# A change to a kernel

A Trainium2 kernel in raw Bass. Each change is traced through the code before it is run; then its result is given, and at the end why.

## The inputs

From the reference program:

~~~python
kernel_name = 'mk_gnn_preln_d2_gnn_r8_27dfb2'
~~~

The reference program's inputs, by name, type and shape:

~~~text
x: float32 [6250, 512]
src: int32 [100000]
dst: int32 [100000]
L0_gnn_W_src: float32 [512, 512]
L0_gnn_b_src: float32 [512]
L0_gnn_W_dst: float32 [512, 512]
L0_gnn_b_dst: float32 [512]
L0_gnn_W_val: float32 [512, 512]
L0_gnn_b_val: float32 [512]
L0_gnn_attn_l: float32 [8, 64]
L0_gnn_attn_r: float32 [8, 64]
L1_gnn_W1: float32 [512, 512]
L1_gnn_b1: float32 [512]
L1_gnn_W2: float32 [512, 512]
L1_gnn_b2: float32 [512]
~~~

## The kernel

This version passes the check below. Parts that the changes do not touch are left out, as marked.

~~~python
import numpy as np
import concourse.bass as bass
from concourse import mybir
from contextlib import ExitStack
F32 = mybir.dt.float32
BF16 = mybir.dt.bfloat16
F16 = mybir.dt.float16
I32 = mybir.dt.int32
ALU = mybir.AluOpType
ACT = mybir.ActivationFunctionType
AX = mybir.AxisListType
ds = bass.ds
P = 128
N, E, D, H = 6250, 100000, 512, 8
F = D // H
KC = D // P
TILES = -(-N // P)
NP = TILES * P
LAST = N - (TILES - 1) * P
J = -(-E // P)
EP = J * P
SLOTS = 8
BANKS = 4
AW = D + H
class Cut:
    def __init__(self, chunks):
        self.chunks = chunks
        self.edges = chunks * P
        self.groups = EP // self.edges
        self.slots = SLOTS // chunks
        unroll = 2 * self.slots
        self.steps = -(-(self.groups + TILES - 1) // unroll) * unroll
        self.blocks = -(-self.steps // P)
GAT, GCN = Cut(2), Cut(1)
UNITS = J // 2
RING = {2: 4, 1: 8}
GE = GAT.edges
GROUPS = GAT.groups
SP = GAT.steps
XL = 8
OS = 8
EARLY_X1 = 20
IDX = 24
PER_IDX = IDX // 2
GPAD = -(-J // IDX) * IDX
LAG = 2
OFFS = 8
MSGS = 3
PAIRS = 3
WB = 12
JB = 17
HB = J // JB
EB = 13
EL_BATCHES = 22
PCOLS = J - EL_BATCHES * EB
PB = -(-PCOLS // P)
Q = 4
ZW = 184
KT = 4
NA = -(-TILES // KT)
EARLY = 6
V1 = 28
HB1 = TILES // 2
HT = 4
ER_LOAD = 104
SB = 7
BIG = 1e38
EPS = 1e-5
SLOPE = 0.2
class Step:
    def __init__(self, k, j, count, inner, turn=None):
        self.k, self.j, self.count, self.inner, self.turn = k, j, count, inner, turn
    def live(self, lag=0):
        return self.inner or 0 <= self.k - lag < self.count
    def past(self, n, lag=0):
        return self.inner or self.k - lag >= n
def pipelined(eng, count, unroll, lag, body, tail=0):
    lo = -(-(lag + unroll) // unroll) * unroll
    hi = lo + (count - tail - lo) // unroll * unroll
    for k in range(lo):
        body(Step(k, k % unroll, count, False, k // unroll))
    if hi > lo:
        with eng.Fori(0, (hi - lo) // unroll) as i:
            for j in range(unroll):
                body(Step(i * unroll + (lo + j), j, count, True, i + lo // unroll))
    for k in range(max(lo, hi), count + lag):
        body(Step(k, k % unroll, count, False, k // unroll))
def build(nc, x, src, dst, W_src, b_src, W_dst, b_dst, W_val, b_val, attn_l, attn_r, W1, b1, W2, b2, out):
    ctx = ExitStack()
    with ctx:
        def sb(name, shape, dt=F32):
            return ctx.enter_context(nc.sbuf_tensor(name, shape, dt))
        def ps(name, shape):
            return ctx.enter_context(nc.psum_tensor(name, shape, F32))
        def sem(name):
            return ctx.enter_context(nc.semaphore(name))
        def dram(name, shape, dt=F32):
            return nc.dram_tensor(name, shape, dt, kind="Internal").ap()
        src_rows = dram("src_rows", [GROUPS, GE], I32)
        dst_rows = dram("dst_rows", [GROUPS, GE], I32)
        el_tab = dram("el_tab", [NP, H])
        er_tab = dram("er_tab", [EP + NP, H])
# ... lines 103 to 106 left out
        low_tab = dram("low_tab", [PB * P, P], F16)
# ... lines 108 to 113 left out
        edge = sb("edge", [P, 2 * J * H])
# ... lines 115 to 117 left out
        ident = sb("ident", [P, P])
# ... lines 119 to 139 left out
        src_flat = sb("src_flat", [P, GCN.steps], I32)
        need_i = [sb(f"need_i{c.chunks}", [P, c.blocks], I32) for c in (GAT, GCN)]
        slotcol_i = [sb(f"slotcol_i{c.chunks}", [P, c.blocks], I32) for c in (GAT, GCN)]
        ends_row = sb("ends_row", [1, UNITS + 1], I32)
        src_group = sb("src_group", [P, GPAD], I32)
        ndrel = [sb(f"ndrel{c.chunks}", [P, c.steps * c.chunks]) for c in (GAT, GCN)]
        slot_i = [sb(f"slot_i{c.chunks}", [1, 8 + c.blocks * P], I32) for c in (GAT, GCN)]
        hist = sb("hist", [P, TILES])
        dinv = sb("dinv", [P, TILES])
        ind = sb("ind", [P, TILES])
        small = sb("small", [P, 8, TILES])
        er_idx = sb("er_idx", [P, TILES], I32)
        el_idx = sb("el_idx", [P, 2, EB], I32)
        el_rows = sb("el_rows", [P, 2, EB * H])
        zeros = el_rows[:, :, :].rearrange("p b n -> p (b n)")[:, 0:ZW]
        sc_rows = sb("sc_rows", [P, SB, H])
        sc_idx = sb("sc_idx", [P, SB], I32)
        row_idx = sb("row_idx", [P, 2, IDX], I32)
        slot_row = [src_flat[0:1, 0:GAT.steps], src_flat[0:1, 0:GCN.steps]]
        need_row = [src_flat[0:1, GAT.steps:GAT.steps + GAT.steps // 2],
                    ndrel[0][0:1, 0:GCN.steps // 2].bitcast(I32)]
        edgecols_i = sb("edgecols_i", [P, 2], I32)
        edgecols = sb("edgecols", [P, 2])
        stepcols = [sb(f"stepcols{c.chunks}", [P, 6, c.blocks]) for c in (GAT, GCN)]
        tail_st = sb("tail_st", [P, 2, H])
        carry = sb("carry", [P, H])
        el = edge[:, 0:J * H].rearrange("p (j h) -> p j h", h=H)
# ... lines 167 to 173 left out
        eler = eler_hots[:, :].rearrange("p (t q) -> p t q", q=2 * H)
# ... lines 175 to 184 left out
        def x1_early(t):
            return early_x1[:, t, :] if t < 8 else rows[:, t - 8, :] if t < 16 else wmat[:, t - 16, 0:D]
        class Region:
            def __init__(self, ap):
                self.ap, self.at = ap, 0
            def __call__(self, n):
                self.at += n
                assert self.at <= self.ap.shape[1]
                return self.ap[:, self.at - n:self.at]
# ... lines 194 to 212 left out
        low_f = part(J)
# ... lines 214 to 231 left out
        ringed = part.at
        halves = [slice(half * (J // 2), (half + 1) * (J // 2)) for half in range(2)]
        b_i = [part(c.blocks * 2 * c.edges).bitcast(I32).rearrange("p (b s e) -> p b s e", b=c.blocks, s=2)
               for c in (GAT, GCN)]
        b_f = part(2 * 2 * GE).rearrange("p (b s e) -> p b s e", b=2, s=2)
        src_far = part(Q * P).bitcast(F16).rearrange("p (b n) -> p b n", b=2)
        el_parts = part(3 * NA * KT * H // 2).bitcast(BF16).rearrange("p (s k h a) -> p s k h a", s=3, k=KT, h=H)
        el_rest = part(TILES * H).rearrange("p (t h) -> p t h", h=H)
        low_T = part(PB * P // 2).bitcast(F16).rearrange("p (b n) -> p b n", n=P)
        def ht_out(slot):
            return rows[:, (4, 5, 0, 1)[slot], :]
        def acc(t):
            return big[:, ds(t * AW, D)]
        def first(t):
            return big[:, ds(t * D, D)]
        mm = [ps("mm0", [P, D]), ps("mm1", [P, D])]
        tr = [ps("tr0", [P, D]), ps("tr1", [P, D])]
        sm = [ps("sm0", [P, D]), ps("sm1", [P, D])]
        hist_ps = ps("hist_ps", [P, D])
        misc = ps("misc", [P, D])
        sum_ps, half_ps = mm + tr, sm + [hist_ps, misc]
# ... lines 253 to 258 left out
        dve_setup, folded = sem("dve_setup"), sem("folded")
        x_in = [sem(f"x_in{c}") for c in range(TILES // XL + 1)]
        stat_set, ln_set, std_set, h_set, h_turned, hT_set, eler_set, eler_sum = map(sem, (
            "stat_set", "ln_set", "std_set", "h_set", "h_turned", "hT_set", "eler_set", "eler_sum"))
        ht_in = x_in[0:HT]
        far_dist, far_set = sem("far_dist"), sem("far_set")
        el_kept, er_zeroed, wval_in, v_sum, v_set, step_of_set = map(sem, (
            "el_kept", "er_zeroed", "wval_in", "v_sum", "v_set", "step_of_set"))
        v_kept = [sem("v_kept0"), sem("v_kept1")]
        el_in = [sem("el_in0"), sem("el_in1")]
        srcdst_in = [sem("srcdst_in0"), sem("srcdst_in1")]
        er_scattered, er_in, w_kept, el_idx_set, sc_idx_set = map(sem, (
            "er_scattered", "er_in", "w_kept", "el_idx_set", "sc_idx_set"))
        el_placed = sem("el_placed")
        w_in = [sem(f"w_in{k}") for k in range(GAT.blocks)]
        dve_prep, pe_prep, hot_set, hot_used, std_deg, er_idx_set, w_exp = map(sem, (
            "dve_prep", "pe_prep", "hot_set", "hot_used", "std_deg", "er_idx_set", "w_exp"))
        w_turned, w_placed, big_zeroed = map(sem, ("w_turned", "w_placed", "big_zeroed"))
        low_kept, src_hot_set, el_summed, a_hot_set, el_masked, el_picked = map(sem, (
            "low_kept", "src_hot_set", "el_summed", "a_hot_set", "el_masked", "el_picked"))
        low_in = [sem(f"low_in{b}") for b in range(4)]
        ht_kept, low_before = low_in, [16 * len(range(n, TILES, HT)) for n in range(HT)]
        gcn_rows_in = [sem(f"gcn_rows_in{u}") for u in range(RING[1])]
# ... lines 282 to 304 left out
                hT_set=sem(f"{n}_hT_set"), summed=sem(f"{n}_summed"), tab_set=sem(f"{n}_tab_set"),
                seeded=sem(f"{n}_seeded"), kept=[sem(f"{n}_kept0"), sem(f"{n}_kept1")]))
        b_in = [sem("b1_in"), sem("b2_in")]
        y_set, out_set = sem("y_set"), sem("out_set")
        x1_in = x_in + [sem(f"x1_in{n}") for n in range(len(x_in), OS)]
        x1_before = [16 + low_before[n] if n < HT else 16 if n < len(x_in) else 0 for n in range(OS)]
        x1_early_in, out_kept = sem("x1_early_in"), sem("out_kept")
        def slot_total(t, par, per=16):
            return (t - par) * (per // 2) + per
        def all_kept(eng, pair, per=16):
            eng.wait_ge(pair[0], per * ((TILES + 1) // 2))
            eng.wait_ge(pair[1], per * (TILES // 2))
        waits_passed = {eng: sem(f"waits_passed_{eng}") for eng in ("pool", "dve")}
        def wait_alone(name, eng, which, value):
            eng.wait_ge(which, value)
            eng.sem_inc(waits_passed[name], 1)
        def on_all(vec):
            return vec.rearrange("(a n) -> a n", a=1).broadcast_to([P, D])
        block = ctx.enter_context(nc.Block())
# ... lines 324 to 326 left out
        def _(dve):
            def did(ins):
                prep[0] += 1
                ins.then_inc(dve_prep, 1)
                dve.wait_ge(dve_prep, prep[0])
            def issue(ins):
                prep[0] += 1
                ins.then_inc(dve_prep, 1)
            def settle():
                dve.wait_ge(dve_prep, prep[0])
            def turned():
                pe_steps[0] += 1
                dve.wait_ge(pe_prep, pe_steps[0])
# ... lines 340 to 344 left out
            for n, c in enumerate((GAT, GCN)):
                dve.wait_ge(firsts_in[n], 32)
                G = c.groups
# ... lines 348 to 437 left out
            def histogram(b, par, begun):
                if begun:
                    dve.wait_ge(hot_used, b - 1)
                dve.tensor_tensor(hot_low[:, par, :, :],
                                  low_f[:, ds(b * JB, JB)].unsqueeze(2).to_broadcast([P, JB, P]),
                                  iota[:, :].unsqueeze(1).to_broadcast([P, JB, P]), ALU.is_equal).then_inc(hot_set, 1)
                dve.tensor_tensor(hot_blk[:, par, :, :],
                                  blk_f[:, ds(b * JB, JB)].unsqueeze(2).to_broadcast([P, JB, TILES]),
                                  iota[:, 0:TILES].unsqueeze(1).to_broadcast([P, JB, TILES]),
                                  ALU.is_equal).then_inc(hot_set, 1)
            def first_layer(s):
                if s.live() and s.j % 2 == 1:
                    histogram(s.turn * 2 + s.j // 2, s.j // 2 % 2, s.inner or s.k >= 4)
                if s.live(2):
                    t, par = s.k - 2, s.j % 2
                    dve.wait_ge(eler_sum, t + 1)
                    dve.tensor_tensor(eler[:, t, :], mm[par][:, 0:2 * H], blr[:, :], ALU.add).then_inc(eler_set, 1)
            pipelined(dve, TILES, 4, 2, first_layer)
            pipelined(dve, HB - HB1, 2, 0, lambda s: histogram(s.k + HB1, s.j, True))
# ... lines 457 to 466 left out
            did(dve.scalar_tensor_tensor(small[:, 5, :], hist[:, :], 0.0, small[:, 3, :], ALU.is_gt, ALU.mult))
            dve.tensor_tensor(er_idx[:, :], small[:, 5, :], small[:, 0, :], ALU.add).then_inc(er_idx_set, 1)
            did(dve.tensor_scalar(ind[:, :], hist[:, :], 0.0, None, ALU.is_gt))
            dve.wait_ge(h_set, TILES)
# ... lines 471 to 477 left out
            whole = TILES // KT
            def split(at, to):
                as_is = lambda ap: ap[:, 0:whole * KT, :].rearrange("p (a k) h -> p a k h", k=KT)
                parts = el_parts[:, at, :, :, :]
                return ((parts[:, :, :, 0:whole].rearrange("p k h a -> p a k h"), as_is(to)),
                        (parts[:, 0, :, whole], to[:, whole * KT, :]))
            did(dve.memset(el_parts[:, :, 1:, :, whole:], 0.0))
            for part, left in enumerate((eler[:, :, 0:H], el_rest, el_rest)):
                for to, value in split(part, left):
                    issue(dve.tensor_copy(to, value))
                settle()
                if part < 2:
                    for (to, value), (_, rest) in zip(split(part, left), split(part, el_rest)):
                        issue(dve.tensor_tensor(rest, value, to, ALU.subtract))
                    settle()
            marks["parts"] = prep[0]
            turned()
            did(dve.tensor_copy(low_T[:, 0:PB, :], misc[:, 0:PB * P].rearrange("p (b n) -> p b n", n=P)))
            marks["low_T"] = prep[0]
            blocks = [(n, c, b) for n, c in enumerate((GAT, GCN)) for b in range(c.blocks)]
            def to_turn(i):
                n, c, b = blocks[i]
                if b == 0:
                    if n == 1:
                        dve.wait_ge(chunks_in, 32)
                    dve.wait_ge(srcdst_in[n], 16 * c.blocks)
                half = b_f[:, i % 2, :, 0:c.edges]
                if n == 1:
                    issue(dve.tensor_copy(half[:, 0, :], b_i[n][:, b, 0, :]))
                issue(dve.tensor_scalar(half[:, 1, :], b_i[n][:, b, 1, :], tile0[n][:, b:b + 1], -1.0,
                                        ALU.subtract, ALU.mult))
                marks[f"block{i}"] = prep[0]
# ... lines 510 to 551 left out
            pipelined(dve, PCOLS // Q, 4, 3, pick)
            dve.wait_ge(el_picked, PCOLS // Q)
            dve.wait_ge(borders_in, 32)
            did(dve.tensor_copy(edgecols[:, :], edgecols_i[:, :]))
# ... lines 556 to 563 left out
            def carries(local, is_max, back):
# ... lines 565 to 585 left out
                did(dve.tensor_copy(carry[:, :], misc[:, 2 * P:2 * P + H]))
            dve.wait_ge(er_in, 16)
            def er_local(h):
                issue(dve.tensor_tensor_scan(top[:, :, h], cont[:, 0:J], er[:, :, h], 0.0, ALU.mult, ALU.add))
# ... lines 590 to 593 left out
            marks["er"] = prep[0]
            def scores(at):
                did(dve.tensor_tensor(el[:, at, :], el[:, at, :], er[:, at, :], ALU.add))
                did(dve.scalar_tensor_tensor(el[:, at, :], el[:, at, :], SLOPE, el[:, at, :], ALU.mult, ALU.max))
            early, late = slice(0, PCOLS), slice(PCOLS, J)
            scores(early)
            for h in range(H):
                issue(dve.tensor_tensor_scan(top[:, early, h], pen[:, early], el[:, early, h], -BIG, ALU.add, ALU.max))
            settle()
            dve.wait_ge(el_placed, EL_BATCHES)
            scores(late)
            def top_local(h):
                issue(dve.tensor_tensor_scan(top[:, late, h], pen[:, late], el[:, late, h], top[:, PCOLS - 1, h:h + 1],
                                             ALU.add, ALU.max))
            carries(top_local, True, False)
            for h in range(H):
                issue(dve.scalar_tensor_tensor(top[:, :, h], pen_head, carry[:, h:h + 1], top[:, :, h], ALU.add, ALU.max))
            settle()
            marks["top"] = prep[0]
            def back_local(h):
                issue(dve.tensor_tensor_scan(top[:, ::-1, h], pen[:, 1:J + 1][:, ::-1], top[:, ::-1, h], -BIG,
                                             ALU.add, ALU.max))
# ... lines 616 to 626 left out
            did(dve.memset(big[:, scanned:ringed], 0.0))
            dve.wait_ge(w_kept, 32)
            for b in range(GAT.blocks):
                n_w = min(P, SP - b * P)
# ... lines 631 to 636 left out
            def load_offs(a, k):
                return nc.values_load_multi_w_load_instructions(
                    a["slot"][0:1, ds(k, OFFS)], engines=(mybir.EngineType.DVE,), min_val=0,
                    max_val=(TILES - 1) * AW, skip_runtime_bounds_check_because="clamped when the table is made")[1]
# ... lines 641 to 674 left out
                def step(s):
                    if s.j % OFFS == 0:
                        offs[0] = load_offs(a, s.k)
                    if s.live(LAG):
                        w, bank = s.k - LAG, (s.j - LAG) % BANKS
                        dve.wait_ge(a["step_sum"], w + 1)
                        if s.past(1, LAG):
                            dve.wait_ge(a["acc_added"], w)
                        o = offs[0][s.j % OFFS]
                        dve.tensor_tensor(big[:, ds(o, D)], big[:, ds(o, D)], sum_ps[bank][:, :], ALU.add).then_inc(a["acc_added"], 1)
# ... lines 685 to 688 left out
            def bank_out(m, s, lag):
                if s.live(lag):
                    t, par = s.k - lag, (s.j - lag) % 2
                    dve.wait_ge(m["turned"], t + 1)
                    if s.past(2, lag):
                        dve.wait_ge(m["summed"], t - 1)
                    dve.tensor_copy(rows[:, 4 + par, :], tr[par][:, :]).then_inc(m["hT_set"], 1)
# ... lines 696 to 736 left out
            def between(s):
                if s.live():
                    t = s.k
                    dve.scalar_tensor_tensor(acc(t), acc(t), dinv[:, ds(t, 1)], bias[:, :],
                                             ALU.mult, ALU.add).then_inc(mids[1]["y_set"], 1)
                bank_out(mids[1], s, 2)
# ... lines 743 to 747 left out
            def finish(s, base, x1):
                if s.live():
                    t = s.k + base
                    dve.scalar_tensor_tensor(acc(t), acc(t), dinv[:, ds(t, 1)], bias[:, :],
                                             ALU.mult, ALU.add).then_inc(y_set, 1)
                if s.live(1):
                    t = s.k - 1 + base
                    dve.wait_ge(y_set, t + 1)
                    dve.scalar_tensor_tensor(acc(t), acc(t), 0.0, x1(s.k - 1, (s.j - 1) % OS),
                                             ALU.max, ALU.add).then_inc(out_set, 1)
            dve.wait_ge(x1_early_in, 16 * EARLY_X1)
            pipelined(dve, EARLY_X1, OS, 1, lambda s: finish(s, 0, lambda k, slot: x1_early(k)))
            def loaded(k, slot):
                dve.wait_ge(x1_in[slot], (k - slot) * (16 // OS) + (16 + x1_before[slot]))
                return gcn_ring[:, slot, :]
            pipelined(dve, TILES - EARLY_X1, OS, 1, lambda s: finish(s, EARLY_X1, loaded))
        @block.sync
        def _(sp):
# ... lines 766 to 776 left out
            def load_firsts(n, c):
                by_group = dst_line.rearrange("(g e) -> g e", e=c.edges)
                with nc.allow_non_contiguous_dma(reason="first and last dst of every group"):
                    for s in range(2):
                        sp.dma_start(g_i[n][s], by_group[:, s * (c.edges - 1):s * (c.edges - 1) + 1].rearrange(
                            "g e -> e g")).then_inc(firsts_in[n], 16)
# ... lines 783 to 797 left out
            sp.dma_start(first(TILES - 1)[0:LAST, :], x[(TILES - 1) * P:N, :]).then_inc(x_in[TILES // XL], 16)
            sp.dma_start(src_flat[:, 0:J], src_rows.rearrange("g e -> (g e)").rearrange("(p j) -> p j", j=J)).then_inc(edges_in, 16)
            sp.wait_ge(folded, 10)
            sp.dma_start(wmat[:, :, 0:D], W_val.rearrange("(k p) n -> p k n", p=P)).then_inc(wval_in, 16)
# ... lines 802 to 812 left out
            sp.dma_start(er_tab[0:EP, :].rearrange("(p j) h -> p (j h)", j=J).rearrange("p (r n) -> p r n", n=ZW),
                         zeros.unsqueeze(1).to_broadcast([P, J * H // ZW, ZW])).then_inc(er_zeroed, 16)
            def keep_ht(s):
                t = s.k
                sp.wait_ge(hT_set, t + 1)
                sp.dma_start(ht_tab[ds(t, 1), :, :].rearrange("a p n -> p (a n)"), ht_out(s.j)).then_inc(ht_kept[s.j], 16)
# ... lines 819 to 821 left out
            whole = GCN.groups // P
            sp.dma_start(b_i[1][:, 0:whole, 0, :], src_chunks[0:whole * P, :].rearrange(
                "(b p) e -> p b e", p=P)).then_inc(chunks_in, 16)
            sp.dma_start(b_i[1][0:GCN.groups - whole * P, whole, 0, :], src_chunks[whole * P:, :]).then_inc(chunks_in, 16)
            sp.wait_ge(eler_set, TILES)
            sp.dma_start(el_tab.rearrange("(t p) h -> p t h", p=P), eler[:, :, 0:H]).then_inc(el_kept, 16)
            for n in range(HT):
                sp.wait_ge(ht_kept[n], 16 * len(range(n, TILES, HT)))
            sp.wait_ge(dve_prep, marks["low_T"])
            sp.dma_start(low_tab.rearrange("(b r) n -> r b n", r=P), low_T[:, :, :]).then_inc(low_kept, 16)
            sp.wait_ge(low_kept, 16)
            def load_tabs(n):
                steps = (GAT, GCN)[n].steps
                sp.wait_ge(ends_kept, 32)
                sp.wait_ge(tabs_kept, 64)
                sp.dma_start(ends_row[:, 0:UNITS], ends_tab[n]).then_inc(tabs_in, 16)
                sp.dma_start(slot_row[n], slot_tab[n].rearrange("b p -> (b p)")[0:steps].rearrange(
                    "(a n) -> a n", a=1)).then_inc(tabs_in, 16)
                with nc.allow_non_contiguous_dma(reason="the count of every second step"):
                    sp.dma_start(need_row[n], need_tab[n].rearrange("b p -> (b p)")[0:steps].rearrange(
                        "(a n two) -> a n two", a=1, two=2)[:, :, 1]).then_inc(tabs_in, 16)
            def load_idx(at, b):
                sp.dma_start(row_idx[:, b, :], src_group[:, ds(at, IDX)]).then_inc(idx_in[b], 16)
            def relay(a, done):
                units, freed, free = a["units"], a["freed"], [None]
                def step(s):
                    g, u = s.k, s.j % units
                    sp.wait_ge(a["rows_in"][u], (g - u) * (32 // units) + (32 + a["rows_before"][u]))
                    sp.sem_inc(a["rows_ready"], 1)
                    if s.j % PER_IDX == 0 and (s.inner or g + PER_IDX < UNITS):
# ... lines 852 to 859 left out
                    if s.past(freed):
                        sp.wait_ge(done, free[0][s.j % 4])
                        sp.sem_inc(a["slot_free"], 1)
                pipelined(sp, UNITS, 2 * PER_IDX, 0, step)
            def load_low(s):
                if s.past(4):
                    sp.wait_ge(src_hot_set, (s.k - 3) * (KT - 1))
                    sp.wait_ge(far_dist, s.k - 3)
                if not s.inner and s.k == ER_LOAD:
                    sp.wait_ge(er_scattered, 16 * TILES)
                    sp.dma_start(er.rearrange("p j h -> p (j h)"),
                                 er_tab[0:EP, :].rearrange("(p j) h -> p (j h)", j=J)).then_inc(er_in, 16)
                sp.dma_start(low_all[:, s.j, :], low_tab[ds(s.k * Q, Q), :].rearrange("q n -> (q n)").rearrange(
                    "(a n) -> a n", a=1).broadcast_to([P, Q * P])).then_inc(low_in[s.j], 16)
            pipelined(sp, PCOLS // Q, 4, 0, load_low, tail=PCOLS // Q - ER_LOAD)
            sp.wait_ge(dve_prep, marks["tables"])
            load_idx(0, 0)
            sp.wait_ge(el_placed, EL_BATCHES)
            load_tabs(0)
            by_part = w_tab.rearrange("g n -> (g n)").rearrange("(p n) -> p n", p=P)
            for half, at in enumerate(halves):
                at = slice(at.start * H, at.stop * H)
                sp.wait_ge(w_exp, half + 1)
                sp.dma_start(by_part[:, at], edge[:, at]).then_inc(w_kept, 16)
            sp.wait_ge(v_sum, TILES)
            sp.dma_start(wmat[:, :, 0:D], W1.rearrange("(k p) n -> p k n", p=P)).then_inc(mids[0]["w_in"], 16)
            relay(agg[0], agg[0]["msg_set"])
            sp.wait_ge(rden_set, 2)
            load_tabs(1)
            def keep_table(m, tab, s, lag):
                if s.live(lag):
                    t, par = s.k - lag, (s.j - lag) % 2
                    sp.wait_ge(m["tab_set"], t + 1)
                    sp.dma_start(tab[ds(t * P, P), :], rows[:, 6 + par, :]).then_inc(m["kept"][par], 16)
# ... lines 894 to 918 left out
            def between(s):
                keep_table(mids[1], h3_tab, s, 0)
# ... lines 921 to 930 left out
            def load_x1(k, slot):
                sp.dma_start(gcn_ring[:, slot, :], x1_tab[ds((k + EARLY_X1) * P, P), :]).then_inc(x1_in[slot], 16)
            for slot in range(OS):
                load_x1(slot, slot)
            def keep_early(s):
                t = s.k
                sp.wait_ge(out_set, t + 1)
                sp.dma_start(out[ds(t * P, P), :], acc(t)).then_inc(out_kept, 16)
            pipelined(sp, EARLY_X1, OS, 0, keep_early)
            def keep_late(s):
                t = s.k + EARLY_X1
                sp.wait_ge(out_set, t + 1)
                if s.inner or t < TILES - 1:
                    sp.dma_start(out[ds(t * P, P), :], acc(t)).then_inc(out_kept, 16)
                else:
                    sp.dma_start(out[t * P:N, :], acc(t)[0:LAST, :]).then_inc(out_kept, 16)
                if s.inner or t + OS < TILES:
                    load_x1(s.k + OS, s.j)
# ... lines 949 to 951 left out
        def _(pool):
# ... lines 953 to 955 left out
            pool.memset(edgecols_i[:, :], -1).then_inc(pad_set, 1)
            pool.memset(zeros, 0.0).then_inc(pad_set, 1)
            pool.memset(ident[:, :], 0.0).then_inc(const_set, 1)
            pool.memset(ones[:, :], 1.0).then_inc(const_set, 1)
            pool.memset(tri[:, :], 1.0).then_inc(const_set, 1)
# ... lines 961 to 974 left out
            for n, c in enumerate((GAT, GCN)):
                pool.wait_ge(dve_prep, marks[f"gidx{n}"])
                for b in range(c.blocks):
                    for s, tab in enumerate((src_rows, dst_rows)):
                        if s == 0:
                            continue
                        by_group = tab if c.chunks == 2 else tab.rearrange("g (c e) -> (g c) e", e=c.edges)
                        pool.indirect_dma_start(b_i[n][:, b, s, :], None, by_group,
                                                bass.IndirectOffsetOnAxis(ap=gidx[n][:, b:b + 1], axis=0)).then_inc(srcdst_in[n], 16)
            pool.wait_ge(el_kept, 16)
            pool.wait_ge(edges_in, 16)
            def batch(s):
                g, b = s.k, s.j
                if s.live():
                    pool.tensor_copy(el_idx[:, b, :], src_flat[:, ds(g * EB + PCOLS, EB)]).then_inc(el_idx_set, 1)
                    wait_alone("pool", pool, el_idx_set, g + 1)
                    for n in range(EB):
                        pool.indirect_dma_start(
                            el_rows[:, b, n * H:(n + 1) * H], None, el_tab,
                            bass.IndirectOffsetOnAxis(ap=el_idx[:, b, n:n + 1], axis=0)).then_inc(el_in[b], 16)
                if s.live(1):
                    g, b = s.k - 1, (s.j - 1) % 2
                    wait_alone("pool", pool, el_in[b], (g - b) * (8 * EB) + 16 * EB)
                    pool.tensor_copy(edge[:, ds(g * (EB * H) + PCOLS * H, EB * H)], el_rows[:, b, :]).then_inc(el_placed, 1)
                    wait_alone("pool", pool, el_placed, g + 1)
            for k in range(EARLY):
                batch(Step(k, k % 2, EL_BATCHES, False))
            pool.wait_ge(er_idx_set, 1)
            pool.wait_ge(er_zeroed, 16)
            for i in range(TILES // SB):
                if i > 0:
                    wait_alone("pool", pool, er_scattered, i * (16 * SB))
                pool.tensor_copy(sc_idx[:, :], er_idx[:, i * SB:(i + 1) * SB]).then_inc(sc_idx_set, 1)
                pool.tensor_copy(sc_rows[:, :, :], eler[:, i * SB:(i + 1) * SB, H:2 * H]).then_inc(sc_idx_set, 1)
                wait_alone("pool", pool, sc_idx_set, i * 2 + 2)
                for n in range(SB):
                    pool.indirect_dma_start(er_tab, bass.IndirectOffsetOnAxis(ap=sc_idx[:, n:n + 1], axis=0),
                                            sc_rows[:, n, :], None).then_inc(er_scattered, 16)
                batch(Step(EARLY + i, (EARLY + i) % 2, EL_BATCHES, False))
            for k in range(EARLY + TILES // SB, EL_BATCHES + 1):
                batch(Step(k, k % 2, EL_BATCHES, False))
            pool.wait_ge(dve_prep, marks["er"])
            pool.memset(big[:, ringed:], 0.0).then_inc(big_zeroed, 1)
            pool.wait_ge(w_kept, 32)
            for b in range(GAT.blocks):
                if b >= 2:
                    pool.wait_ge(w_turned, 4 * (b - 1))
                pool.indirect_dma_start(w_rows[:, b % 2, :], None, w_tab,
                                        bass.IndirectOffsetOnAxis(ap=gidx[0][:, b:b + 1], axis=0)).then_inc(w_in[b], 16)
            def gather(tab, a, ring):
                def step(s):
                    g, u, b = s.k, s.j % a["units"], s.j // PER_IDX
                    if s.past(a["units"]):
                        wait_alone("pool", pool, a["slot_free"], g - a["units"] + 1)
                    if s.j % PER_IDX == 0:
                        wait_alone("pool", pool, idx_in[b], s.turn * 16 + (16 + a["idx_before"][b]))
                    for i in range(2):
                        n = s.j % PER_IDX * 2 + i
                        pool.indirect_dma_start(
                            ring[:, 2 * u + i, :], None, tab,
                            bass.IndirectOffsetOnAxis(ap=row_idx[:, b, n:n + 1], axis=0)).then_inc(a["rows_in"][u], 16)
                pipelined(pool, UNITS, 2 * PER_IDX, 0, step)
            pool.wait_ge(dve_prep, marks["tables"])
            all_kept(pool, v_kept)
            gather(v_tab, agg[0], rows)
            def seed(m, s, lag):
                if s.live(lag):
                    t, par = s.k - lag, (s.j - lag) % 2
                    wait_alone("pool", pool, m["tab_set"], t + 1)
                    pool.tensor_tensor(acc(t), rows[:, 6 + par, :], rows[:, 6 + par, :], ALU.add).then_inc(m["seeded"], 1)
            def residual(s):
                if s.live():
                    t, par = s.k, s.j
                    wait_alone("pool", pool, xr_scaled, t + 1)
                    wait_alone("pool", pool, xb_set, t + 1)
                    pool.tensor_tensor(acc(t), acc(t), rows[:, par, :], ALU.add).then_inc(x1_set, 1)
                if s.live(5):
                    t, par = s.k - 5, (s.j - 5) % 2
                    wait_alone("pool", pool, x1_kept[par], slot_total(t, par))
                seed(mids[0], s, 5)
# ... lines 1055 to 1059 left out
            def between(s):
                seed(mids[1], s, 3)
# ... lines 1062 to 1068 left out
            def load_ht(t, slot):
                act.dma_start(ht_ring[:, slot, :], ht_tab[ds(t, 1), :, :].rearrange("a p n -> p (a n)")).then_inc(ht_in[slot], 16)
# ... lines 1071 to 1093 left out
            def value(s):
                t, par = s.k, s.j % 2
                act.wait_ge(v_sum, t + 1)
                if s.past(2):
                    act.wait_ge(v_kept[par], slot_total(t - 2, par))
                act.activation(rows[:, par, :], sm[par][:, :], ACT.Copy).then_inc(v_set, 1)
                if s.inner or t + HT < TILES:
                    load_ht(t + HT, s.j)
                act.wait_ge(v_set, t + 1)
                act.dma_start(v_tab[ds(t * P, P), :], rows[:, par, :]).then_inc(v_kept[par], 16)
# ... lines 1104 to 1106 left out
            def far(s):
                g, par = s.k, s.j % 2
                act.wait_ge(low_in[s.j], (g - s.j) * 4 + (16 + low_before[s.j]))
                act.activation(src_far[:, par, :], low_all[:, s.j, :], ACT.Abs, bias=far_id[:, 0:1]).then_inc(far_dist, 1)
                act.wait_ge(far_dist, g + 1)
                if s.past(2):
                    act.wait_ge(el_summed, g - 1)
                act.activation(src_hot[:, par, KT - 1, :], src_far[:, par, :], ACT.Relu,
                               bias=ones[:, 0:1], scale=-1.0).then_inc(far_set, 1)
# ... lines 1116 to 1121 left out
            def weights_out(n, b):
                at = ds(n * WB, WB) if isinstance(n, int) and n * WB + WB <= SP or not isinstance(n, int) else slice(n * WB, SP)
                n_w = WB if not isinstance(n, int) else min(WB, SP - n * WB)
                act.activation(w_ps[b][:, 0:n_w, :], w_step[:, at, :], ACT.Copy).then_inc(w_ps_set, 1)
# ... lines 1126 to 1155 left out
            def table_out(m, s, lag):
                if s.live(lag):
                    t, par = s.k - lag, (s.j - lag) % 2
                    act.wait_ge(m["summed"], t + 1)
                    if s.past(2, lag):
                        act.wait_ge(m["seeded"], t - 1)
                        act.wait_ge(m["kept"][par], slot_total(t - 2, par))
                    act.activation(rows[:, 6 + par, :], mm[par][:, :], ACT.Copy).then_inc(m["tab_set"], 1)
# ... lines 1164 to 1178 left out
            def between(s):
                if s.live(1):
                    t, par = s.k - 1, (s.j - 1) % 2
                    act.wait_ge(mids[1]["y_set"], t + 1)
                    if s.past(2, 1):
                        act.wait_ge(mids[1]["turned"], t - 1)
                    act.activation(rows[:, 2 + par, :], acc(t), ACT.Relu,
                                   scale=dinv[:, ds(t, 1)]).then_inc(mids[1]["h_set"], 1)
                table_out(mids[1], s, 3)
# ... lines 1188 to 1190 left out
        def _(pe):
# ... lines 1192 to 1212 left out
            def turn(bank, slot, done):
                for k in range(KC):
                    last = nc.tensor.transpose(bank[:, k * P:(k + 1) * P], rows[:, slot, k * P:(k + 1) * P], ident[:, :])
                last.then_inc(done, 1)
            def product(bank, slot, rhs, done):
                for k in range(KC):
                    last = nc.tensor.matmul(bank, rows[:, slot, k * P:(k + 1) * P], rhs(k), start=(k == 0), stop=(k == KC - 1))
                last.then_inc(done, 1)
            def histogram(b, par):
                pe.wait_ge(hot_set, 2 * b + 2)
                for j in range(JB):
                    first_one = isinstance(b, int) and b == 0 and j == 0
                    last_one = isinstance(b, int) and b == HB - 1 and j == JB - 1
                    last = pe.matmul(hist_ps[:, 0:TILES], hot_low[:, par, j, :], hot_blk[:, par, j, :],
                                     start=first_one, stop=last_one)
                last.then_inc(hot_used, 1)
            def first_layer(s):
                if s.live():
# ... lines 1231 to 1235 left out
                if s.live(1):
# ... lines 1237 to 1240 left out
                    for k in range(KC):
                        last = pe.matmul(mm[slot % 2][:, 0:2 * H], ht_out(slot)[:, k * P:(k + 1) * P], wmat[:, k, D:D + 2 * H],
                                         start=(k == 0), stop=(k == KC - 1))
                    last.then_inc(eler_sum, 1)
                if s.live() and s.j % 2 == 1:
                    histogram(s.turn * 2 + s.j // 2, s.j // 2 % 2)
            pipelined(pe, TILES, HT, 1, first_layer)
            def value(s):
                t, par = s.k, s.j % 2
                pe.wait_ge(ht_in[s.j], (t - s.j) * 4 + 32)
                if s.past(2):
                    pe.wait_ge(v_set, t - 1)
                for k in range(KC):
                    last = pe.matmul(sm[par][:, :], ht_ring[:, s.j, k * P:(k + 1) * P], wmat[:, k, 0:D],
                                     start=(k == 0), stop=(k == KC - 1))
                last.then_inc(v_sum, 1)
            values_done = [HB - HB1]
            def values(n):
                for t in range(values_done[0], values_done[0] + n):
                    value(Step(t, t % HT, TILES, False))
                values_done[0] += n
            def value_and_histogram(s):
                value(s)
                histogram(s.k + HB1, s.j % 2)
            pe.wait_ge(wval_in, 16)
            pipelined(pe, HB - HB1, HT, 0, value_and_histogram, tail=1)
            values(1)
            pe.wait_ge(dve_prep, marks["hist"])
            pe.matmul(misc[:, 0:TILES], ones[:, :], hist[:, :], start=True, stop=True)
            pe.matmul(misc[:, P:P + TILES], tri[:, :], hist[:, :], start=True, stop=True).then_inc(pe_prep, 1)
            values(1)
            pe.wait_ge(dve_prep, marks["low"])
            for b in range(PB):
                last = pe.transpose(misc[:, b * P:(b + 1) * P], low_f[:, b * P:(b + 1) * P], ident[:, :])
            last.then_inc(pe_prep, 1)
            values(2)
            i = 0
            for c in (GAT, GCN):
                for b in range(c.blocks):
                    pe.wait_ge(dve_prep, marks[f"block{i}"])
                    for s in range(1 if c.chunks == 2 else 0, 2):
                        for h in range(c.chunks):
                            last = pe.transpose(tr[i % 2][:, (c.chunks * s + h) * P:(c.chunks * s + h + 1) * P],
                                                b_f[:, i % 2, s, h * P:(h + 1) * P], ident[:, :])
                    last.then_inc(pe_prep, 1)
                    i += 1
                    if i in (4, 8):
                        values(1)
            assert values_done[0] == V1
            def pick(s):
# ... lines 1291 to 1295 left out
                for q in range(Q):
                    for kt in range(KT):
                        for part in range(3):
                            last = pe.matmul(sum_ps[bank][:, q * NA * H:(q + 1) * NA * H],
                                             src_hot[:, par, kt, q * P:(q + 1) * P], el_parts[:, part, kt, :, :],
                                             start=(kt == 0 and part == 0), stop=(kt == KT - 1 and part == 2))
                last.then_inc(el_summed, 1)
            pipelined(pe, PCOLS // Q, 4, 0, pick)
            for n, before in enumerate((3, 9, 5)):
                values(before)
                pe.wait_ge(dve_prep, marks["ends"][n])
                for i in range(2):
                    last = pe.transpose(misc[0:H, i * P:(i + 1) * P], tail_st[:, i, :], ident[:, :])
                last.then_inc(pe_prep, 1)
                pe.wait_ge(dve_prep, marks["carried"][n])
                lo = 1 if n == 2 else 0
                pe.transpose(misc[:, 2 * P:2 * P + H], carry_row[:, 2, lo:lo + P], ident[0:H, 0:H]).then_inc(pe_prep, 1)
            values(TILES - values_done[0])
            for b in range(GAT.blocks):
# ... lines 1315 to 1325 left out
                def step(s):
                    w, bank = s.k, s.j % PAIRS
                    pe.wait_ge(a["onehot_set"], w + 1)
                    pe.wait_ge(w_col_set, w + 1)
                    pe.wait_ge(a["msg_set"], w + 1)
                    if s.past(PAIRS):
                        pe.wait_ge(a["acc_added"], 2 * (w - PAIRS + 1))
                    for n in range(2):
                        for bank_ps, lo, hi in ((sum_ps[bank], 0, AW // 2), (half_ps[bank], AW // 2, AW)):
                            last = pe.matmul(bank_ps[:, 0:hi - lo], onehot[:, s.j % 2, n, :], msgs[:, s.j % MSGS, n, lo:hi],
                                             start=(n == 0), stop=(n == 1))
                    last.then_inc(a["step_sum"], 1)
# ... lines 1338 to 1381 left out
_INS = ["x", "src", "dst", "L0_gnn_W_src", "L0_gnn_b_src", "L0_gnn_W_dst", "L0_gnn_b_dst", "L0_gnn_W_val", "L0_gnn_b_val",
        "L0_gnn_attn_l", "L0_gnn_attn_r", "L1_gnn_W1", "L1_gnn_b1", "L1_gnn_W2", "L1_gnn_b2"]
def kernel(**inputs):
    import concourse.bacc as bacc
    from concourse.bass_utils import run_bass_kernel_spmd as run
    nc = bacc.Bacc("TRN2", target_bir_lowering=False, num_devices=1)
    arrays, args = {}, []
    for name in _INS:
        a = np.ascontiguousarray(inputs[name])
        arrays[name] = a
        args.append(nc.dram_tensor(name, a.shape, mybir.dt.from_np(a.dtype), kind="ExternalInput").ap())
    out = nc.dram_tensor("out", [N, D], F32, kind="ExternalOutput").ap()
    build(nc, *args, out)
    return run(nc, [arrays], core_ids=[0]).results[0]["out"]
~~~

## The check

Each version is built for the chip and then run in the instruction-level simulator with its race detector on. The run must end, and the outputs must be finite and agree with the reference within bounds. A version can fail by a data race, a semaphore race, a deadlock, NaN or inf, wrong values, a read of memory that it has not written, or a refusal by the build. The simulator fills memory that was never written with NaN and refuses most reads of bytes that still belong to an earlier tile.

## Change 1, to the kernel above

~~~diff
--- before.py
+++ after.py
@@ -50,20 +50,19 @@
 WB = 12
 JB = 17
 HB = J // JB
-EB = 13
-EL_BATCHES = 22
-PCOLS = J - EL_BATCHES * EB
+AHEAD = 8
+GCOLS = 286
+PCOLS = J - GCOLS
 PB = -(-PCOLS // P)
 Q = 4
 ZW = 184
 KT = 4
 NA = -(-TILES // KT)
-EARLY = 6
+EARLY = min(80, GCOLS)
 V1 = 28
 HB1 = TILES // 2
 HT = 4
 ER_LOAD = 104
-SB = 7
 BIG = 1e38
 EPS = 1e-5
 SLOPE = 0.2
@@ -149,11 +148,7 @@
         ind = sb("ind", [P, TILES])
         small = sb("small", [P, 8, TILES])
         er_idx = sb("er_idx", [P, TILES], I32)
-        el_idx = sb("el_idx", [P, 2, EB], I32)
-        el_rows = sb("el_rows", [P, 2, EB * H])
-        zeros = el_rows[:, :, :].rearrange("p b n -> p (b n)")[:, 0:ZW]
-        sc_rows = sb("sc_rows", [P, SB, H])
-        sc_idx = sb("sc_idx", [P, SB], I32)
+        zeros = sb("zeros", [P, ZW])[:, :]
         row_idx = sb("row_idx", [P, 2, IDX], I32)
         slot_row = [src_flat[0:1, 0:GAT.steps], src_flat[0:1, 0:GCN.steps]]
         need_row = [src_flat[0:1, GAT.steps:GAT.steps + GAT.steps // 2],
@@ -238,6 +233,10 @@
         el_parts = part(3 * NA * KT * H // 2).bitcast(BF16).rearrange("p (s k h a) -> p s k h a", s=3, k=KT, h=H)
         el_rest = part(TILES * H).rearrange("p (t h) -> p t h", h=H)
         low_T = part(PB * P // 2).bitcast(F16).rearrange("p (b n) -> p b n", n=P)
+        def low_blocks():
+            whole, rest = divmod(PCOLS, P)
+            blocks = [((misc, hist_ps)[lo // BANKS], lo, min(BANKS, whole - lo), P) for lo in range(0, whole, BANKS)]
+            return blocks + [(sum_ps[0], whole, 1, rest)] * (rest > 0)
         def ht_out(slot):
             return rows[:, (4, 5, 0, 1)[slot], :]
         def acc(t):
@@ -267,9 +266,8 @@
         v_kept = [sem("v_kept0"), sem("v_kept1")]
         el_in = [sem("el_in0"), sem("el_in1")]
         srcdst_in = [sem("srcdst_in0"), sem("srcdst_in1")]
-        er_scattered, er_in, w_kept, el_idx_set, sc_idx_set = map(sem, (
-            "er_scattered", "er_in", "w_kept", "el_idx_set", "sc_idx_set"))
-        el_placed = sem("el_placed")
+        er_in, w_kept = map(sem, ("er_in", "w_kept"))
+        er_scattered = [sem("er_scattered0"), sem("er_scattered1")]
         w_in = [sem(f"w_in{k}") for k in range(GAT.blocks)]
         dve_prep, pe_prep, hot_set, hot_used, std_deg, er_idx_set, w_exp = map(sem, (
             "dve_prep", "pe_prep", "hot_set", "hot_used", "std_deg", "er_idx_set", "w_exp"))
@@ -311,6 +309,11 @@
         x1_early_in, out_kept = sem("x1_early_in"), sem("out_kept")
         def slot_total(t, par, per=16):
             return (t - par) * (per // 2) + per
+        def all_landed(eng, pair, count):
+            for b in range(2):
+                n = sum(1 for k in range(count) if k // AHEAD % 2 == b)
+                if n:
+                    eng.wait_ge(pair[b], 16 * n)
         def all_kept(eng, pair, per=16):
             eng.wait_ge(pair[0], per * ((TILES + 1) // 2))
             eng.wait_ge(pair[1], per * (TILES // 2))
@@ -492,7 +495,9 @@
                     settle()
             marks["parts"] = prep[0]
             turned()
-            did(dve.tensor_copy(low_T[:, 0:PB, :], misc[:, 0:PB * P].rearrange("p (b n) -> p b n", n=P)))
+            for bank, lo, n, rows_in in low_blocks():
+                issue(dve.tensor_copy(low_T[0:rows_in, lo:lo + n, :], bank[0:rows_in, 0:n * P].rearrange("p (b n) -> p b n", n=P)))
+            settle()
             marks["low_T"] = prep[0]
             blocks = [(n, c, b) for n, c in enumerate((GAT, GCN)) for b in range(c.blocks)]
             def to_turn(i):
@@ -600,7 +605,7 @@
             for h in range(H):
                 issue(dve.tensor_tensor_scan(top[:, early, h], pen[:, early], el[:, early, h], -BIG, ALU.add, ALU.max))
             settle()
-            dve.wait_ge(el_placed, EL_BATCHES)
+            all_landed(dve, el_in, GCOLS)
             scores(late)
             def top_local(h):
                 issue(dve.tensor_tensor_scan(top[:, late, h], pen[:, late], el[:, late, h], top[:, PCOLS - 1, h:h + 1],
@@ -828,8 +833,10 @@
             for n in range(HT):
                 sp.wait_ge(ht_kept[n], 16 * len(range(n, TILES, HT)))
             sp.wait_ge(dve_prep, marks["low_T"])
-            sp.dma_start(low_tab.rearrange("(b r) n -> r b n", r=P), low_T[:, :, :]).then_inc(low_kept, 16)
-            sp.wait_ge(low_kept, 16)
+            by_block = low_tab.rearrange("(b r) n -> r b n", r=P)
+            for bank, lo, n, rows_in in low_blocks():
+                sp.dma_start(by_block[0:rows_in, lo:lo + n, :], low_T[0:rows_in, lo:lo + n, :]).then_inc(low_kept, 16)
+            sp.wait_ge(low_kept, 16 * len(low_blocks()))
             def load_tabs(n):
                 steps = (GAT, GCN)[n].steps
                 sp.wait_ge(ends_kept, 32)
@@ -866,7 +873,7 @@
                     sp.wait_ge(src_hot_set, (s.k - 3) * (KT - 1))
                     sp.wait_ge(far_dist, s.k - 3)
                 if not s.inner and s.k == ER_LOAD:
-                    sp.wait_ge(er_scattered, 16 * TILES)
+                    all_landed(sp, er_scattered, TILES)
                     sp.dma_start(er.rearrange("p j h -> p (j h)"),
                                  er_tab[0:EP, :].rearrange("(p j) h -> p (j h)", j=J)).then_inc(er_in, 16)
                 sp.dma_start(low_all[:, s.j, :], low_tab[ds(s.k * Q, Q), :].rearrange("q n -> (q n)").rearrange(
@@ -874,7 +881,7 @@
             pipelined(sp, PCOLS // Q, 4, 0, load_low, tail=PCOLS // Q - ER_LOAD)
             sp.wait_ge(dve_prep, marks["tables"])
             load_idx(0, 0)
-            sp.wait_ge(el_placed, EL_BATCHES)
+            all_landed(sp, el_in, GCOLS)
             load_tabs(0)
             by_part = w_tab.rearrange("g n -> (g n)").rearrange("(p n) -> p n", p=P)
             for half, at in enumerate(halves):
@@ -983,36 +990,22 @@
                                                 bass.IndirectOffsetOnAxis(ap=gidx[n][:, b:b + 1], axis=0)).then_inc(srcdst_in[n], 16)
             pool.wait_ge(el_kept, 16)
             pool.wait_ge(edges_in, 16)
-            def batch(s):
-                g, b = s.k, s.j
-                if s.live():
-                    pool.tensor_copy(el_idx[:, b, :], src_flat[:, ds(g * EB + PCOLS, EB)]).then_inc(el_idx_set, 1)
-                    wait_alone("pool", pool, el_idx_set, g + 1)
-                    for n in range(EB):
-                        pool.indirect_dma_start(
-                            el_rows[:, b, n * H:(n + 1) * H], None, el_tab,
-                            bass.IndirectOffsetOnAxis(ap=el_idx[:, b, n:n + 1], axis=0)).then_inc(el_in[b], 16)
-                if s.live(1):
-                    g, b = s.k - 1, (s.j - 1) % 2
-                    wait_alone("pool", pool, el_in[b], (g - b) * (8 * EB) + 16 * EB)
-                    pool.tensor_copy(edge[:, ds(g * (EB * H) + PCOLS * H, EB * H)], el_rows[:, b, :]).then_inc(el_placed, 1)
-                    wait_alone("pool", pool, el_placed, g + 1)
-            for k in range(EARLY):
-                batch(Step(k, k % 2, EL_BATCHES, False))
+            def collect(lo, hi):
+                for n in range(lo, hi):
+                    if n % AHEAD == 0 and n >= 2 * AHEAD:
+                        pool.wait_ge(el_in[n // AHEAD % 2], n // (2 * AHEAD) * (16 * AHEAD))
+                    at = PCOLS + n
+                    pool.indirect_dma_start(el[:, at, :], None, el_tab, bass.IndirectOffsetOnAxis(
+                        ap=src_flat[:, at:at + 1], axis=0)).then_inc(el_in[n // AHEAD % 2], 16)
+            collect(0, EARLY)
             pool.wait_ge(er_idx_set, 1)
             pool.wait_ge(er_zeroed, 16)
-            for i in range(TILES // SB):
-                if i > 0:
-                    wait_alone("pool", pool, er_scattered, i * (16 * SB))
-                pool.tensor_copy(sc_idx[:, :], er_idx[:, i * SB:(i + 1) * SB]).then_inc(sc_idx_set, 1)
-                pool.tensor_copy(sc_rows[:, :, :], eler[:, i * SB:(i + 1) * SB, H:2 * H]).then_inc(sc_idx_set, 1)
-                wait_alone("pool", pool, sc_idx_set, i * 2 + 2)
-                for n in range(SB):
-                    pool.indirect_dma_start(er_tab, bass.IndirectOffsetOnAxis(ap=sc_idx[:, n:n + 1], axis=0),
-                                            sc_rows[:, n, :], None).then_inc(er_scattered, 16)
-                batch(Step(EARLY + i, (EARLY + i) % 2, EL_BATCHES, False))
-            for k in range(EARLY + TILES // SB, EL_BATCHES + 1):
-                batch(Step(k, k % 2, EL_BATCHES, False))
+            for t in range(TILES):
+                if t % AHEAD == 0 and t >= 2 * AHEAD:
+                    pool.wait_ge(er_scattered[t // AHEAD % 2], t // (2 * AHEAD) * (16 * AHEAD))
+                pool.indirect_dma_start(er_tab, bass.IndirectOffsetOnAxis(ap=er_idx[:, t:t + 1], axis=0),
+                                        eler[:, t, H:2 * H], None).then_inc(er_scattered[t // AHEAD % 2], 16)
+            collect(EARLY, GCOLS)
             pool.wait_ge(dve_prep, marks["er"])
             pool.memset(big[:, ringed:], 0.0).then_inc(big_zeroed, 1)
             pool.wait_ge(w_kept, 32)
@@ -1270,8 +1263,10 @@
             pe.matmul(misc[:, P:P + TILES], tri[:, :], hist[:, :], start=True, stop=True).then_inc(pe_prep, 1)
             values(1)
             pe.wait_ge(dve_prep, marks["low"])
-            for b in range(PB):
-                last = pe.transpose(misc[:, b * P:(b + 1) * P], low_f[:, b * P:(b + 1) * P], ident[:, :])
+            for bank, lo, n, rows_in in low_blocks():
+                for b in range(n):
+                    at = (lo + b) * P
+                    last = pe.transpose(bank[0:rows_in, b * P:(b + 1) * P], low_f[:, at:at + rows_in], ident[:, :])
             last.then_inc(pe_prep, 1)
             values(2)
             i = 0
~~~

### Trace

1. The diff, hunk by hunk.
 - Constants: `AHEAD = 8`, `GCOLS = 286`, `PCOLS = J - GCOLS`, `EARLY = 80`; `SB`, `EB` and `EL_BATCHES` go.
 - SBUF: `el_idx`, `el_rows`, `sc_rows`, `sc_idx` go; `zeros` becomes its own tensor.
 - `low_blocks()` names banks `misc`, `hist_ps`, `sum_ps[0]`.
 - Semaphores: `er_scattered` becomes a pair; `el_idx_set`, `sc_idx_set`, `el_placed` go. `all_landed` is new.
 - DVE: copies to `low_T` by block; the wait before `scores(late)` uses `el_in`.
 - SP: `low_tab` stored by block; waits on `low_kept`, `er_scattered`, `el_in`.
 - Pool: gathers go straight into `el`, indexed by `src_flat`; scatters go straight from `eler`, indexed by `er_idx`.
 - PE: transposes of `low_f` follow `low_blocks()`.

2. Constants. J = ceil(100000/128) = 782. The old PCOLS was 782 - 22*13 = 496; the new one is 782 - 286 = 496. PB = 4, `PCOLS // Q` = 124 and the `tail` stays 20, so `s.k == ER_LOAD` (104) is still met outside the device loop. Region sizes formed from these do not move.

3. Space per partition. Removed: 104 + 832 + 224 + 28 = 1188 bytes. Added: 184*4 = 736. SBUF use falls. Semaphores: four names go and a pair comes.

4. `low_blocks()`: divmod(496, 128) = (3, 112). It yields (`misc`, 0, 3, 128) and (`sum_ps[0]`, 3, 1, 112). PE writes `misc` columns 0..383 from `low_f` columns 0..383, then `mm0[0:112, 0:128]` from `low_f[:, 384:496]`. Input [128, 112] against a 128 by 128 identity gives [112, 128], and the output starts at partition 0. Each output lies in one 2 KiB bank. The increment sits on the last transpose; the Trainium skill states that TensorE matmuls complete in program order, so both banks are complete at `turned()`.

5. Does that write to `mm0` meet a DVE read of the first layer? The last reader is `dve.tensor_tensor(eler[:, t, :], mm[par]...)` with t = 48, par = 0. Before the transposes PE has passed `pe.wait_ge(dve_prep, marks["hist"])`, because `hist` is an operand of its matmuls. The DVE work on `hist` follows `pipelined(dve, TILES, 4, 2, first_layer)` and the remaining histograms on the same queue. The skill calls VectorE's queue strict FIFO, and 23 more histograms lie between (HB - HB1 = 46 - 24 = 22, plus those inside the last trips). PE reaches `mm0` only after that read. The values running on PE and ACT meanwhile use `sm`, not `mm`.

6. Does a later PE write to `mm0` overtake the DVE copy? The copies are followed by `settle()`. PE next waits on `marks["block0"]`, set after `marks["low_T"]` on the same counter, before any block transpose, and `pick` comes after those. Closed. The inner lines of `pick` are left out, but this wait precedes it.

7. `low_T[112:128, 3, :]` is never written. The SP store takes `low_T[0:rows_in, ...]`, so rows 496..511 of `low_tab` stay unwritten. `load_low` reads `ds(s.k * Q, Q)`; the last trip is 123, rows 492..495. Row index is b*128 + r, which matches column `at`. No unwritten byte is read. `low_kept` totals 32 for two stores and the wait is 16*2 = 32.

8. Gather counts. n = 0..15 go without a wait, eight on each semaphore. n = 16: `el_in[0]` >= 128, reached only by n = 0..7. n = 24: `el_in[1]` >= 128. n = 80, the first in the second call: group 10, `el_in[0]` >= 5*128 = 640, groups 0, 2, 4, 6, 8. n = 280: group 35, `el_in[1]` >= 17*128 = 2176, groups 1..33. At every wait all increments issued so far on that semaphore are demanded, so no later DMA can fill the count. `all_landed(…, 286)`: 18*8 = 144 gives 2304; 17*8 + 6 = 142 gives 2272. Both are the exact totals.

9. Scatter counts. t = 16: `[0]` >= 128; t = 24: `[1]` >= 128; t = 32 and 40: 256; t = 48: `[0]` >= 384 = 24 scatters. Totals: 25*16 = 400 and 24*16 = 384, which `all_landed(sp, er_scattered, TILES)` asks for. SP reads `er_tab` only afterwards.

10. Sources held longer. `er_idx` is complete at `er_idx_set`. `eler` is complete because Pool passed `el_kept`, which SP raises after `eler_set` reaches TILES. `src_flat[:, 0:J]` is covered by `edges_in`. Is any of them overwritten while DMAs read? `load_tabs(0)` writes row 0 of `src_flat`, and SP first waits on all of `el_in`. DVE reads of `eler[:, :, 0:H]` are only reads. Overwriters of `eler_hots` are not printed; anything after `er_in` is ordered after the scatters landed.

11. Destination. `el[:, at, :]` is edge columns at*8..at*8+7, at = 496..781, the same bytes the removed copy filled. `pick` and `scores(early)` stay below 496. DVE reads the late part after both totals. The first 80 columns may land before `er_idx_set`, where 65 could before; the aliases of `edge` are left out, so nothing is shown against the other 15.

12. Neighbours on Pool. The removed waits also held `pool.memset(big[:, ringed:], 0.0)` until all gathers landed. That memset touches `big`, while gathers in flight touch `edge`, `src_flat` and `el_tab`. Its `marks["er"]` wait remains. `w_rows` follows `w_kept`, which SP raises after all of `el_in`. `zeros` is set by Pool under `pad_set` and now nothing overwrites it while SP copies it out.

13. Deadlock and the in-flight amount. `collect` waits only on its own DMAs, and the scatters wait on DVE's `er_idx_set` and SP's `er_zeroed`, neither of which needs a gather. At most 16 gathers plus 16 scatters are outstanding; before it was up to 26 gathers plus 7 scatters. Scatter rows come from the same `er_idx` values, and seven of them already ran unordered together.

14. Weighing. Counts match exactly, new sources are written and held, and the unwritten corner of `low_T` is never read. The riskiest new access is the transpose into `mm0`; `pe.wait_ge(dve_prep, marks["hist"])` closes it on the front side and the `block0` wait on the back. What remains is unseen aliasing of `edge` and `eler_hots`. The forecast is a pass.

Verdict before the run: it passes the check (chance of passing: 84 in 100).

### Result

The version passed the check. It also gave the right result on a Trainium2 chip.

## Why change 1 passed

A near version failed with a semaphore race:

~~~text
SemaphoreRace: Pool (I-8011) waits for semaphore $142 el_in >= 128, which can be met by Pool (I-7963) (incremented it to 16), Pool (I-7966) (incremented it to 32), Pool (I-7969) (incremented it to 48), Pool (I-7972) (incremented it to 64), Pool (I-7975) (incremented it to 80), Pool (I-7978) (incremented it to 96), Pool (I-7981) (incremented it to 112), Pool (I-7984) (incremented it to 128) and also by Pool (I-7987) (incremented it to 144), Pool (I-7990) (incremented it to 160), Pool (I-7993) (incremented it to 176), Pool (I-7996) (incremented it to 192), Pool (I-7999) (incremented it to 208), Pool (I-8002) (incremented it to 224), Pool (I-8005) (incremented it to 240), Pool (I-8008) (increme [cut]
~~~

From that version to this one (the hunks that bear on the fault; one other is left out):

~~~diff
--- before.py
+++ after.py
@@ -265,7 +265,8 @@
             "el_kept", "er_zeroed", "wval_in", "v_sum", "v_set", "step_of_set"))
         v_kept = [sem("v_kept0"), sem("v_kept1")]
-        el_in = sem("el_in")
+        el_in = [sem("el_in0"), sem("el_in1")]
         srcdst_in = [sem("srcdst_in0"), sem("srcdst_in1")]
-        er_scattered, er_in, w_kept = map(sem, ("er_scattered", "er_in", "w_kept"))
+        er_in, w_kept = map(sem, ("er_in", "w_kept"))
+        er_scattered = [sem("er_scattered0"), sem("er_scattered1")]
         w_in = [sem(f"w_in{k}") for k in range(GAT.blocks)]
         dve_prep, pe_prep, hot_set, hot_used, std_deg, er_idx_set, w_exp = map(sem, (
@@ -309,4 +310,9 @@
         def slot_total(t, par, per=16):
             return (t - par) * (per // 2) + per
+        def all_landed(eng, pair, count):
+            for b in range(2):
+                n = sum(1 for k in range(count) if k // AHEAD % 2 == b)
+                if n:
+                    eng.wait_ge(pair[b], 16 * n)
         def all_kept(eng, pair, per=16):
             eng.wait_ge(pair[0], per * ((TILES + 1) // 2))
@@ -600,5 +606,5 @@
                 issue(dve.tensor_tensor_scan(top[:, early, h], pen[:, early], el[:, early, h], -BIG, ALU.add, ALU.max))
             settle()
-            dve.wait_ge(el_in, 16 * GCOLS)
+            all_landed(dve, el_in, GCOLS)
             scores(late)
             def top_local(h):
@@ -876,5 +882,5 @@
             sp.wait_ge(dve_prep, marks["tables"])
             load_idx(0, 0)
-            sp.wait_ge(el_in, 16 * GCOLS)
+            all_landed(sp, el_in, GCOLS)
             load_tabs(0)
             by_part = w_tab.rearrange("g n -> (g n)").rearrange("(p n) -> p n", p=P)
@@ -988,8 +994,8 @@
                 for n in range(lo, hi):
                     if n % AHEAD == 0 and n >= 2 * AHEAD:
-                        pool.wait_ge(el_in, 16 * (n - AHEAD))
+                        pool.wait_ge(el_in[n // AHEAD % 2], n // (2 * AHEAD) * (16 * AHEAD))
                     at = PCOLS + n
                     pool.indirect_dma_start(el[:, at, :], None, el_tab, bass.IndirectOffsetOnAxis(
-                        ap=src_flat[:, at:at + 1], axis=0)).then_inc(el_in, 16)
+                        ap=src_flat[:, at:at + 1], axis=0)).then_inc(el_in[n // AHEAD % 2], 16)
             collect(0, EARLY)
             pool.wait_ge(er_idx_set, 1)
@@ -997,7 +1003,7 @@
             for t in range(TILES):
                 if t % AHEAD == 0 and t >= 2 * AHEAD:
-                    pool.wait_ge(er_scattered, 16 * (t - AHEAD))
+                    pool.wait_ge(er_scattered[t // AHEAD % 2], t // (2 * AHEAD) * (16 * AHEAD))
                 pool.indirect_dma_start(er_tab, bass.IndirectOffsetOnAxis(ap=er_idx[:, t:t + 1], axis=0),
-                                        eler[:, t, H:2 * H], None).then_inc(er_scattered, 16)
+                                        eler[:, t, H:2 * H], None).then_inc(er_scattered[t // AHEAD % 2], 16)
             collect(EARLY, GCOLS)
             pool.wait_ge(dve_prep, marks["er"])
~~~

The riskiest part is throttling many gathers and scatters with counts while later ones are already in flight. The lines that keep it right are `pool.wait_ge(el_in[n // AHEAD % 2], n // (2 * AHEAD) * (16 * AHEAD))` and the matching increment index. At n = 16 the wait asks `el_in[0]` for 128, and only gathers 0..7 have been issued on it; 8..15 count on `el_in[1]`. Every later wait asks for all that its semaphore has been given.

The near version kept one `el_in` and waited for `16 * (n - AHEAD)`: 128 at n = 16, with 256 already issued. Its message lists the increments up to 128 and those from 144 on as able to meet the wait.

The rule, from the message and from the Trainium skill's DMA page, is that a partial count shared by DMAs in flight does not say which have landed. `er_scattered` had the same form; its failure was not run. The near version's consumer waits asked for the full totals, so its harm on a chip is unclear and not run.

The direct reads and writes hold too: `all_landed(dve, el_in, GCOLS)` stands before `scores(late)`, and `all_landed(sp, el_in, GCOLS)` before `load_tabs(0)` rewrites `src_flat`.

The trace in hindsight. The forecast was right. Step 8 decided it: each wait demands every increment so far issued on its semaphore, with totals 2304 and 2272. Step 9 does the same for the scatters, 400 and 384.

Step 5 is false in "23 more histograms lie between" and "plus those inside the last trips". The DVE read for t = 48 comes at `s.k` = 50, after all 24 histograms of `first_layer`, so exactly 46 - 24 = 22 follow. The ordering still holds through `hist`.

Steps 10 and 11 left the unprinted aliases of `eler_hots` and `edge` open, and step 6 the inner lines of `pick`. The simulator pass shows no race there in that run, and the chip run gave the right result.

To carry over. When a change lets DMAs run ahead and throttles them by count, check that each wait asks for all increments yet issued on its semaphore, or that those it leaves out are ordered after the ones it counts; alternating two semaphores by group keeps one group in flight while the other's count is exact.
